# A change to a kernel

A Trainium2 kernel in raw Bass. Each change is traced through the code before it is run; then its result is given, and at the end why.

## The inputs

From the reference program:

~~~python
kernel_name = 'mk_flamingo_gated_d2_seqx_r8_daa9d4'
~~~

The reference program's inputs, by name, type and shape:

~~~text
x: float32 [16, 64, 256]
ctx_2048: float32 [16, 64, 256]
g_xattn: float32 [2]
g_ffn: float32 [2]
L0_xattn_ln_w: float32 [256]
L0_xattn_ln_b: float32 [256]
L0_xattn_wq: float32 [2048, 256]
L0_xattn_wq_scale: float32 []
L0_xattn_q_in_scale: float32 [256]
L0_xattn_wqx: float32 [2048, 256]
L0_xattn_wqx_scale: float32 []
L0_xattn_qx_in_scale: float32 [256]
L0_xattn_wk: float32 [1024, 256]
L0_xattn_wk_scale: float32 []
L0_xattn_k_in_scale: float32 [256]
L0_xattn_wv: float32 [1024, 256]
L0_xattn_wv_scale: float32 []
L0_xattn_v_in_scale: float32 [256]
L0_xattn_w_kv_x: float32 [2048, 256]
L0_xattn_qln_w: float32 [128]
L0_xattn_qln_b: float32 [128]
L0_xattn_kln_w: float32 [128]
L0_xattn_kln_b: float32 [128]
L0_xattn_qxln_w: float32 [128]
L0_xattn_qxln_b: float32 [128]
L0_xattn_kxln_w: float32 [128]
L0_xattn_kxln_b: float32 [128]
L0_xattn_wproj: float32 [256, 4096]
L0_xattn_proj_w_scale: float32 []
L0_xattn_proj_in_scale: float32 []
L0_xattn_proj_smooth: float32 [4096]
L0_ffn_router_w: float32 [32, 256]
L0_ffn_w_gate: float32 [32, 256, 96]
L0_ffn_w_up: float32 [32, 256, 96]
L0_ffn_w_down: float32 [32, 96, 256]
L1_xattn_gamma: float32 []
L1_ffn_gate_W_packed: int32 [2048, 128]
L1_ffn_gate_scales: float32 [2048, 8]
L1_ffn_up_W_packed: int32 [2048, 128]
L1_ffn_up_scales: float32 [2048, 8]
L1_ffn_down_W_packed: int32 [256, 1024]
L1_ffn_down_scales: float32 [256, 64]
~~~

## The kernel

This version passes the check below. Parts that the changes do not touch are left out, as marked.

~~~python
from contextlib import ExitStack
import numpy as np
import concourse.bass as bass
from concourse import mybir
ALU = mybir.AluOpType
ACT = mybir.ActivationFunctionType
AX = mybir.AxisListType
F32 = mybir.dt.float32
F32R = mybir.dt.float32r
BF16 = mybir.dt.bfloat16
U16 = mybir.dt.uint16
FP8 = mybir.dt.float8e4
I32 = mybir.dt.int32
P = 128
BATCH, SEQ, HID = 16, 64, 256
TOKENS = BATCH * SEQ
TILES = TOKENS // P
CH = HID // P
# ... lines 19 to 25 left out
EXPERTS, EXPERT_ROWS = 32, 96
# ... lines 27 to 30 left out
def keep_busy(nc, k, bank, count):
    for _ in range(count):
        nc.tensor.matmul(k.ps[:, bank, :].rearrange("p (r n) -> p r n", r=4), k.ident[:],
                         k.ident[:].unsqueeze(1).broadcast_to([P, 4, P]), start=True, stop=True)
# ... lines 35 to 63 left out
def gated_attention(nc, k, a):
    x, ident, vec, ps = k.x, k.ident, k.vec, k.ps
    with ExitStack() as st:
        sb = lambda name, shape, dt: st.enter_context(nc.sbuf_tensor(name, shape, dt))
# ... lines 68 to 107 left out
        names = ("x_in0", "x_in1", "c_in", "v_in", "ident_in", "stats_done", "row_std_done", "row_normed", "c_high",
                 "c_low", "params_ready", "rows_turned", "affine_done", "scaled", "x_round", "quantised",
                 "w_in", "wp_in", "wt_summed", "wt_centred", "wt_hi_done", "wt_lo_done", "wp_hi_done", "wp_lo_done",
                 "proj_ready", "sq_done", "rstd_step", "rstd_ready", "normed", "v_copied", "tq_ready", "tk_ready",
# ... lines 112 to 116 left out
        PROJ, S_BANK, PT_BANK, CAT_BANK = 0, 4, 5, 6
# ... lines 118 to 154 left out
        def _(pe):
            mm = nc.tensor.matmul
            def project(h, i):
# ... lines 158 to 169 left out
                for bank, col, width, kind, wcol in PRODUCTS[par]:
# ... lines 171 to 175 left out
                    for j, (c, left, w) in enumerate(steps):
                        last = mm(ps[:, first + bank, col:col + width], left[:, c, tokens], w[:, c, wcol:wcol + width],
                                  start=(j == 0), stop=(j == len(steps) - 1))
                last.then_inc(s["proj_ready"], 1)
            def turn_tile(h, i):
                n, bank = 4 * h + i, PROJ + 2 * (i % 2)
                pe.wait_ge(s["normed"], n + 1)
                for j in range(4):
                    last = nc.tensor.transpose(ps[:, bank, j * P:j * P + P], qn[:, i % 2, j, :], ident[:])
                last.then_inc(s["tq_ready"], 1)
                for j in range(2):
                    last = nc.tensor.transpose(ps[:, bank + 1, j * P:j * P + P], qn[:, i % 2, 4 + j, :], ident[:])
                last.then_inc(s["tk_ready"], 1)
            def scores(u, r):
# ... lines 190 to 196 left out
                for b in range(8):
                    batch = 8 * (u % 2) + b
                    for head in range(HPG):
                        last = mm(ps[SEQ * head:SEQ * head + SEQ, S_BANK, b * SEQ:b * SEQ + SEQ], qT[:, batch, HPG * r + head, :],
# ... lines 201 to 210 left out
            def values(u, r):
# ... lines 212 to 221 left out
                for pair in range(4):
                    for b in range(2):
                        rows = slice(64 * b, 64 * b + 64)
                        last = mm(ps[:, cat_bank(u, r) + b, pair * P:pair * P + P], v_rows[rows, u % 3, pair, col:col + HD],
# ... lines 226 to 228 left out
            def outputs(u):
                pe.wait_ge(s["catq_ready"], 2 * u + 2)
                pe.wait_ge(s["wp_lo_done"], u // 2 + 1)
                for j in range(2):
                    for q in range(2):
                        t = 2 * j + q
                        steps = [(f, w) for f in range(2 * HPG) for w in (wp_hi, wp_lo)]
                        for n, (f, w) in enumerate(steps):
                            last = mm(ps[:, out_bank(u) + j, q * HID:q * HID + HID],
# ... lines 238 to 240 left out
            def last_outputs(r):
# ... lines 242 to 246 left out
                for t in range(4):
                    steps = [(h, w) for h in range(HPG) for w in (wp_hi, wp_lo)]
                    for n, (h, w) in enumerate(steps):
                        last = mm(ps[:, LAST_BANKS[t], 0:HID], catq_of(LAST)[:, r, h, t * P:t * P + P], w[:, HPG * r + h, :],
# ... lines 251 to 305 left out
        def _(act):
# ... lines 307 to 318 left out
            def squares(h, i):
# ... lines 320 to 324 left out
                for j in range(6):
                    bank = PROJ + 2 * (i % 2) + j // 4
                    last = nc.scalar.activation(square[:, i % 2, j, :], ps[:, bank, (j % 4) * P:(j % 4) * P + P], ACT.Square,
# ... lines 328 to 355 left out
            def exponent(u, r):
                act.wait_ge(s["shifted"], 2 * u + r + 1)
                nc.scalar.activation(probs[:, r], probs[:, r], ACT.Exp, scale=float(HD) ** -0.5).then_inc(s["exp_done"], 1)
# ... lines 359 to 445 left out
        def _(pool):
            nc.gpsimd.memset(k.eps[:], EPS)
# ... lines 448 to 451 left out
            def rstd_of(h, i):
                n = 4 * h + i
                pool.wait_ge(s["sq_done"], n + 1)
                if n >= 2:
                    pool.wait_ge(s["normed"], n - 1)
                nc.gpsimd.tensor_tensor(rstd[:, i % 2, :], sumsq[:, i % 2, :], k.eps[:, 0:6], ALU.add
# ... lines 458 to 489 left out
        def _(dve):
# ... lines 491 to 513 left out
            def weights_low(g, c):
                dve.wait_ge(s["wt_hi_done"], CH * g + c + 1)
                for cols, kind in W_BLOCKS[g % 2]:
                    low, high = wt_lo[:, g % 2, c, cols], wt_hi[:, g % 2, c, cols].bitcast(F32)
                    if kind is None:
                        last = nc.vector.tensor_tensor(low, w_in[:, c, cols], high, ALU.subtract)
                    else:
                        last = nc.vector.scalar_tensor_tensor(low, w_in[:, c, cols], w_scale[:, CH * kind + c:CH * kind + c + 1], high,
# ... lines 522 to 527 left out
            def normalise(h, i):
                n, bank = 4 * h + i, PROJ + 2 * (i % 2)
# ... lines 530 to 533 left out
                both = ps[:, bank:bank + 2, :].rearrange("p b (h d) -> p (b h) d", d=HD)
                nc.vector.tensor_tensor(qn[:, i % 2], both[:, 0:6], rstd[:, i % 2].unsqueeze(2).broadcast_to([P, 6, HD]), ALU.mult
                                        ).then_inc(s["normed"], 1)
# ... lines 537 to 575 left out
            def add_to_rows(first, count):
                rows = x[:, first:first + count, :].rearrange("p t o -> p (t o)")
                nc.vector.scalar_tensor_tensor(rows, acc[:, first:first + count, :].rearrange("p t o -> p (t o)"), out_scale[:, 0:1],
# ... lines 579 to 673 left out
class TurnedNorm:
    def __init__(self, nc, k, st, name, interleaved):
        sb = lambda n, shape, dt: st.enter_context(nc.sbuf_tensor(name + n, shape, dt))
# ... lines 677 to 682 left out
        self.stats_done, self.rstd_step, self.normed, self.turned, self.high, self.low = [
# ... lines 684 to 688 left out
    def vector_rows(self, dve, halves=(0, 1)):
        row_scale(self.nc, dve, self.k.x, self.h, self.mv, self.rstd, self.rstd_step, 0, self.normed, halves)
    def vector_low(self, dve):
        nc, k = self.nc, self.k
        for j in range(2 * CH):
# ... lines 694 to 696 left out
            nc.vector.tensor_tensor(k.hT_lo[:, c, cols], k.ps[:, j, :], k.hT_hi[:, c, cols].bitcast(F32), ALU.subtract
                                    ).then_inc(self.low, 1)
    def tensor(self, pe):
        nc, k = self.nc, self.k
        for j in range(2 * CH):
            half, c = divmod(j, CH)
            if self.interleaved and j == CH:
                keep_busy(nc, k, 7, 2)
            pe.wait_ge(self.normed, 4 * half + 4)
# ... lines 706 to 719 left out
class Context:
    def __init__(self, nc, k, a, st):
        sb = lambda n, shape, dt: st.enter_context(nc.sbuf_tensor("context_" + n, shape, dt))
# ... lines 723 to 728 left out
        self.spread = sb("spread", [P, 4, P], F32R)
# ... lines 730 to 735 left out
        self.rows_in, self.spread_arrived, self.minus_arrived, self.turned_in, self.high, self.zeroed = [
            st.enter_context(nc.semaphore("context_" + n))
            for n in ("rows_in", "spread_arrived", "minus_arrived", "turned_in", "high", "zeroed")]
    def sync(self, sp):
        a = self.a
        sp.dma_start(self.rows[:], a["ctx"].rearrange("b s d -> (b s) d").rearrange("(n p) d -> p n d", p=P)).then_inc(self.rows_in, 16)
        sp.dma_start(self.spread_in[:], a["spread"]).then_inc(self.spread_arrived, 16)
# ... lines 743 to 747 left out
    def scalar_constants(self, act):
        act.wait_ge(self.spread_arrived, 16)
        self.nc.scalar.copy(self.spread[:], self.spread_in[:])
# ... lines 751 to 776 left out
def split_low(nc, split, rows, first, last, done, pars=(0, 1)):
    for par in pars:
        pairs = split[:].rearrange("p (n b) f -> p n b f", b=2)[:, first:last, par]
        low = nc.vector.tensor_tensor(pairs[64:128], rows[64 * par:64 * par + 64, first:last], pairs[0:64].bitcast(F32), ALU.subtract)
        if done is not None:
            low.then_inc(done, 1)
class Router:
    def __init__(self, nc, k, a, st):
        sb = lambda n, shape, dt: st.enter_context(nc.sbuf_tensor("route_" + n, shape, dt))
# ... lines 786 to 798 left out
        self.merge_in, self.merged, self.by_expert_ready, self.rows_stored = [
            st.enter_context(nc.semaphore("route_" + n)) for n in ("merge_in", "merged", "by_expert_ready", "rows_stored")]
# ... lines 801 to 846 left out
    def scalar_exponent(self, act):
        act.wait_ge(self.shifted, 1)
        self.nc.scalar.activation(self.probs[:], self.probs[:], ACT.Exp).then_inc(self.exp_done, 1)
# ... lines 850 to 889 left out
class FourBitWeights:
    WALL = 6 * 2 * P
    def __init__(self, nc, k, a, st):
        sb = lambda n, shape, dt: st.enter_context(nc.sbuf_tensor("ffn_" + n, shape, dt))
# ... lines 894 to 899 left out
        self.spread = sb("spread", [P, 3, HID], U16)
# ... lines 901 to 905 left out
        self.turn = TurnedNorm(nc, k, st, "ffn_", interleaved=True)
# ... lines 907 to 911 left out
    def unpack(self, dve, j, b, step, free):
        nc, s, base = self.nc, self.s, 4 * (2 * j + b)
        if step == 0:
# ... lines 915 to 918 left out
            nc.vector.scalar_tensor_tensor(self.spread[:], c, 4, c, ALU.logical_shift_left, ALU.bitwise_or).then_inc(s["unpack"], 1)
        elif step == 1:
            dve.wait_ge(s["unpack"], base + 1)
            nc.vector.tensor_scalar(self.mag[:], self.spread[:], 2, 0x1C1C, ALU.logical_shift_left, ALU.bitwise_and).then_inc(s["unpack"], 1)
        elif step == 2:
            dve.wait_ge(s["unpack"], base + 1)
            nc.vector.tensor_scalar(self.sign[:], self.spread[:], 4, 0x8080, ALU.logical_shift_left, ALU.bitwise_and).then_inc(s["unpack"], 1)
# ... lines 926 to 937 left out
    def vector_stats_ahead(self, dve, x_done):
        dve.wait_ge(x_done, TILES // 2)
        self.turn.vector_stats(dve, halves=(0,))
    def vector_ahead(self, dve, x_done):
        nc, turn, half = self.nc, self.turn, TILES // 2
        turn.vector_rows(dve, halves=(0,))
        dve.wait_ge(x_done, TILES - 1)
        for n in range(half, TILES - 1):
            nc.vector.bn_stats(turn.stats[:, n, :], turn.k.x[:, n, :]).then_inc(turn.stats_done, 1)
        for n in range(half, TILES - 1):
            dve.wait_ge(turn.stats_done, 2 * half + n - half + 1)
            nc.vector.bn_aggr(turn.mv[:, n, :], turn.stats[:, n, :]).then_inc(turn.stats_done, 1)
    def vector_last_stats(self, dve):
        nc, turn, n = self.nc, self.turn, TILES - 1
        nc.vector.bn_stats(turn.stats[:, n, :], turn.k.x[:, n, :]).then_inc(turn.stats_done, 1)
        dve.wait_ge(turn.stats_done, 2 * TILES - 1)
        nc.vector.bn_aggr(turn.mv[:, n, :], turn.stats[:, n, :]).then_inc(turn.stats_done, 1)
# ... lines 955 to 974 left out
    def gpsimd_ahead(self, pool):
        self.turn.gpsimd(pool, halves=(0,))
def gated_mlp(nc, k, a, name, moe, gain):
    NBLK = 3 if moe else 2
# ... lines 979 to 981 left out
    ps, x, ident = k.ps, k.x, k.ident
    func = ACT.Silu if moe else ACT.Gelu_apprx_tanh
    G_BANK, U_BANK, R_BANK, OUT = 0, 1, 2, 4
    with ExitStack() as st:
        sb = lambda n, shape, dt: st.enter_context(nc.sbuf_tensor(name + n, shape, dt))
        sem = lambda n: st.enter_context(nc.semaphore(name + n))
        if moe:
# ... lines 989 to 996 left out
        act_g = sb("act_g", [P, 2, 512], F32)
        inner = sb("inner", [P, 2, 512], F32)
        in_hi = sb("in_hi", [P, 2, 512], F32R)
        in_lo = sb("in_lo", [P, 2, 512], F32R)
        outT = sb("outT", [P, CH, TOKENS], F32)
        turn = TurnedNorm(nc, k, st, name, interleaved=False) if moe else k.ffn.turn
        router = Router(nc, k, a, st) if moe else None
        s = {n: sem(n) for n in ("pick_in", "shares_in0", "shares_in1", "zeroed", "g_ready", "act_done", "u_ready",
                                 "gated", "r_ready", "inner_done", "in_hi_done", "in_lo_done", "d_done", "out_copied", "turned", "x_updated", "stored")}
        s.update({n: sem(n) for n in ("w_in0", "w_in1", "w_hi_done", "w_lo_done")} if moe else k.ffn.s)
        block = st.enter_context(nc.Block())
        used = "gated" if moe else "inner_done"
        def picked(j, b):
            return isinstance(j, int) and (j, b) == (0, 0)
        @block.sync
        def _(sp):
            def load(j, b, free):
                if free:
                    sp.wait_ge(s["w_lo_done" if moe else "w_ready"], 2 * j + b - 1)
                if moe:
                    sp.dma_start(w_all[:, b, :], a["experts"][2 * j + b]).then_inc(s[f"w_in{b}"], 16)
                else:
                    k.ffn.load(sp, j, b)
            def load_shares(j, b, blk, free):
                n = NBLK * b + blk
                if free:
                    sp.wait_ge(s["inner_done"], 2 * NBLK * 2 * j + 2 * n - 2)
                row = 0
                while row < P:
                    expert, skip = divmod(P * blk + row, EXPERT_ROWS)
                    count = min(EXPERT_ROWS - skip, P - row)
                    e = 4 * (2 * j + b) + expert
                    sp.dma_start(shares[row:row + count, n % 2, :], router.stored_rows[bass.ds(e, 1), :].broadcast_to([count, TOKENS])
                                 ).then_inc(s[f"shares_in{n % 2}"], 16)
                    row += count
            if moe:
                router.sync(sp)
                load(0, 0, False)
                sp.dma_start(pick[:], a["pick"]).then_inc(s["pick_in"], 16)
                load(0, 1, False)
                k.context.sync(sp)
                load(1, 0, True)
                router.sync_store(sp)
                load_shares(0, 1, 0, False)
                load_shares(0, 1, 1, False)
                load_shares(0, 1, 2, True)
                def step(j, more):
                    load(j, 1, True)
                    for blk in range(NBLK):
                        load_shares(j, 0, blk, True)
                    if more:
                        load(j + 1, 0, True)
                    for blk in range(NBLK):
                        load_shares(j, 1, blk, True)
                with sp.Fori(1, STEPS // 2 - 1) as j:
                    step(j, True)
                step(STEPS // 2 - 1, False)
            else:
                with sp.Fori(1, STEPS // 2) as j:
                    load(j, 0, True)
                    load(j, 1, True)
            if not moe:
                out_rows = k.out.rearrange("b s d -> (b s) d").rearrange("(n p) d -> p n d", p=P)
                for q in range(TILES // 2):
                    sp.wait_ge(s["x_updated"], q + 1)
                    sp.dma_start(out_rows[:, 2 * q:2 * q + 2, :], x[:, 2 * q:2 * q + 2, :]).then_inc(s["stored"], 16)
                sp.wait_ge(s["stored"], 16 * (TILES // 2))
        @block.gpsimd
        def _(pool):
            nc.gpsimd.memset(zero[:], 0.0).then_inc(s["zeroed"], 1)
            def low(j, b, free):
                pool.wait_ge(s["w_hi_done"], 2 * j + b + 1)
                for piece in range(0, WALL, LOW_PIECE):
                    cols = slice(piece, piece + LOW_PIECE)
                    last = nc.gpsimd.tensor_tensor(w_lo[:, b, cols], w_all[:, b, cols], w_hi[:, b, cols].bitcast(F32), ALU.subtract)
                last.then_inc(s["w_lo_done"], 1)
            if moe:
                turn.gpsimd(pool)
                low(0, 0, False)
                low(0, 1, False)
# ... lines 1077 to 1082 stand in the diff
                low(j, 1, True)
# ... lines 1084 to 1090 stand in the diff
                mm(ps[:, OUT + o, :], zero[:, 0:P], zero[:], start=True, stop=False, skip_group_check=True)
# ... lines 1092 to 1097 stand in the diff
                    if not first:
                        pe.wait_ge(s[sem_free], v)
                    steps = [(c, w, h) for c in range(CH) for w, h in ((w_hi, k.hT_hi), (w_lo, k.hT_hi), (w_hi, k.hT_lo))]
                    for n, (c, w, h) in enumerate(steps):
                        col = base + c * WG + blk * P
                        last = mm(ps[:, bank, :], w[:, b, col:col + P], h[:, c, tokens], start=(n == 0), stop=(n == len(steps) - 1))
                    last.then_inc(s[sem_ready], 1)
                if moe and picked(j, b):
                    if first:
                        pe.wait_ge(s["pick_in"], 16)
                        router.tensor_turn(pe)
                        pe.wait_ge(router.rw_copied, 1)
                    else:
                        pe.wait_ge(s["inner_done"], v)
                    mm(ps[:, R_BANK, :], pick[:, blk * P:blk * P + P], k.rwT[:, tokens], start=True, stop=True
                       ).then_inc(s["r_ready"], 1)
                    if first:
                        router.tensor_merge(pe)
            def down(j, b, blk, half):
                v = 2 * NBLK * (2 * j + b) + 2 * blk + half
                pe.wait_ge(s["in_lo_done"], v + 1)
                for o in range(CH):
                    for w, h in ((w_hi, in_hi), (w_lo, in_hi), (w_hi, in_lo)):
                        col = 2 * CH * WG + blk * HID + o * P
                        last = mm(ps[:, OUT + 2 * o + half, :], w[:, b, col:col + P], h[:, half, :],
                                  start=False, stop=False, skip_group_check=True)
                last.then_inc(s["d_done"], 1)
            def steps(j, first):
                for b in range(2):
                    for blk in range(NBLK):
                        for half in range(2):
                            n = (b * NBLK + blk) * 2 + half
                            half_block(j, b, blk, half, first=first and n == 0)
                            if n > 0:
# ... lines 1132 to 1138 stand in the diff
            with pe.Fori(1, STEPS // 2) as j:
                steps(j, False)
            down(STEPS // 2 - 1, 1, NBLK - 1, 1)
            for j in range(2 * CH):
                half, o = divmod(j, CH)
                pe.wait_ge(s["out_copied"], j + 1)
                for t in range(4 * half, 4 * half + 4):
                    bank = t // 2
                    last = nc.tensor.transpose(ps[:, bank, (t % 2) * HID + o * P:(t % 2) * HID + o * P + P],
                                               outT[:, o, t * P:t * P + P], ident[:])
                    if o == CH - 1 and t % 2:
                        last.then_inc(s["turned"], 1)
        @block.scalar
        def _(act):
            def high(j, b, free):
                if moe:
                    act.wait_ge(s[f"w_in{b}"], 16 * (j + 1))
                else:
                    act.wait_ge(s["w_ready"], 2 * j + b + 1)
                if free:
                    act.wait_ge(s["d_done"], 2 * NBLK * (2 * j + b - 1))
                nc.scalar.copy(w_hi[:, b, :], w_all[:, b, :]).then_inc(s["w_hi_done"], 1)
            def unit(j, b, blk, half, first):
                v = 2 * NBLK * (2 * j + b) + 2 * blk + half
                act.wait_ge(s["g_ready"], v + 1)
                if not first:
                    act.wait_ge(s[used], v - 1)
                nc.scalar.activation(act_g[:, half, :], ps[:, G_BANK, :], func).then_inc(s["act_done"], 1)
            def inner_high(j, b, blk, half, first):
                v = 2 * NBLK * (2 * j + b) + 2 * blk + half
                act.wait_ge(s["inner_done"], v + 1)
                if not first:
                    act.wait_ge(s["d_done"], v - 1)
                nc.scalar.copy(in_hi[:, half, :], inner[:, half, :]).then_inc(s["in_hi_done"], 1)
            def steps(j, first):
                for b in range(2):
                    for blk in range(NBLK):
                        for half in range(2):
                            n = (b * NBLK + blk) * 2 + half
                            if n > 0:
                                inner_high(j, (n - 1) // (2 * NBLK), (n - 1) // 2 % NBLK, (n - 1) % 2, first and n < 3)
                            elif not first:
                                inner_high(j - 1, 1, NBLK - 1, 1, False)
                            unit(j, b, blk, half, first and n < 2)
                            if moe and first and n == 0:
                                router.scalar_copy(act)
                                router.scalar_by_expert(act)
                            if n == 1 and (moe or not first):
                                high(j, 1, not first)
                            if moe and first and n in (2, 4):
                                k.context.scalar(act, n // 2 - 1)
                            if moe and first and n == 6:
                                k.context.scalar_constants(act)
                            if moe and first and n == 8:
                                k.context.scalar_values(act)
                            if n == 2 * NBLK + 1 and not (isinstance(j, int) and j == STEPS // 2 - 1):
                                high(j + 1, 0, True)
            if moe:
                turn.scalar(act)
                high(0, 0, False)
                router.scalar_quarters(act)
                router.scalar_exponent(act)
            else:
                turn.scalar(act)
            steps(0, True)
            with act.Fori(1, STEPS // 2 - 1) as j:
                steps(j, False)
            steps(STEPS // 2 - 1, False)
            inner_high(STEPS // 2 - 1, 1, NBLK - 1, 1, False)
            for j in range(2 * CH):
                half, o = divmod(j, CH)
                if o == 0:
                    act.wait_ge(s["d_done"], 2 * NBLK * STEPS - 1 + half)
                nc.scalar.copy(outT[:, o, half * 512:half * 512 + 512], ps[:, OUT + 2 * o + half, :]).then_inc(s["out_copied"], 1)
        @block.vector
        def _(dve):
            def unit(j, b, blk, half, first):
                v = 2 * NBLK * (2 * j + b) + 2 * blk + half
                dve.wait_ge(s["act_done"], v + 1)
                dve.wait_ge(s["u_ready"], v + 1)
                if not first:
                    dve.wait_ge(s["in_lo_done"], v - 1)
                if moe:
                    nc.vector.tensor_tensor(act_g[:, half, :], act_g[:, half, :], ps[:, U_BANK, :], ALU.mult).then_inc(s["gated"], 1)
                    dve.wait_ge(s["gated"], v + 1)
                    if picked(j, b):
                        dve.wait_ge(s["r_ready"], v + 1)
                        share = ps[:, R_BANK, :]
                    else:
                        n = NBLK * b + blk
                        dve.wait_ge(s[f"shares_in{n % 2}"], 32 * (NBLK * j + n // 2 + 1 - (2 if n % 2 == 0 else 1)))
                        share = shares[:, n % 2, half * 512:half * 512 + 512]
                    nc.vector.tensor_tensor(inner[:, half, :], act_g[:, half, :], share, ALU.mult).then_inc(s["inner_done"], 1)
                else:
                    nc.vector.tensor_tensor(inner[:, half, :], act_g[:, half, :], ps[:, U_BANK, :], ALU.mult).then_inc(s["inner_done"], 1)
                dve.wait_ge(s["in_hi_done"], v + 1)
                nc.vector.tensor_tensor(in_lo[:, half, :], inner[:, half, :], in_hi[:, half, :].bitcast(F32), ALU.subtract
                                        ).then_inc(s["in_lo_done"], 1)
            def steps(j, first):
                for b in range(2):
                    for blk in range(NBLK):
                        for half in range(2):
                            n = (b * NBLK + blk) * 2 + half
                            unit(j, b, blk, half, first and n < 2)
                            if moe and first and n in (4, 8):
                                k.context.vector(dve, n // 4 - 1)
                            if not moe and not (isinstance(j, int) and j == STEPS // 2 - 1) and n % (2 * NBLK) > 0:
                                for step in range(2 * (n % (2 * NBLK)) - 2, 2 * (n % (2 * NBLK))):
                                    k.ffn.unpack(dve, j + 1, b, step, True)
            if moe:
                turn.vector_stats(dve)
                router.vector_ident(dve)
                k.context.vector_gain(dve)
                turn.vector_rows(dve)
                turn.vector_low(dve)
                router.vector_choose(dve)
            else:
                k.ffn.vector_last_stats(dve)
                turn.vector_rows(dve, halves=(1,))
                turn.vector_low(dve)
            steps(0, True)
            with dve.Fori(1, STEPS // 2 - 1) as j:
                steps(j, False)
            steps(STEPS // 2 - 1, False)
            for q in range(TILES // 2):
                dve.wait_ge(s["turned"], q + 1)
                rows = x[:, 2 * q:2 * q + 2, :].rearrange("p t o -> p (t o)")
                nc.vector.scalar_tensor_tensor(rows, ps[:, q, :], k.gain[:, gain:gain + 1], rows, ALU.mult, ALU.add
                                               ).then_inc(s["x_updated"], 1)
def mixture_of_experts(nc, k, a):
    k.context_stack = ExitStack()
    k.context = Context(nc, k, a, k.context_stack)
    with ExitStack() as st:
        sb = lambda n, shape, dt: st.enter_context(nc.sbuf_tensor("moe_" + n, shape, dt))
        k.hT_hi = sb("hT_hi", [P, CH, TOKENS], F32R)
        k.hT_lo = sb("hT_lo", [P, CH, TOKENS], F32R)
        k.rwT = sb("rwT", [3 * EXPERTS, TOKENS], BF16)
        gated_mlp(nc, k, a, "moe_", moe=True, gain=2)
def nvfp4_mlp(nc, k, a):
    with ExitStack() as st:
        sb = lambda n, shape, dt: st.enter_context(nc.sbuf_tensor("ffn_" + n, shape, dt))
        k.hT_hi = sb("hT_hi", [P, CH, TOKENS], F32R)
        k.hT_lo = sb("hT_lo", [P, CH, TOKENS], F32R)
        gated_mlp(nc, k, a, "ffn_", moe=False, gain=3)
    k.late_stack.close()
    k.context_stack.close()
def channel_attention(nc, k, a):
    x, ident, vec, ps = k.x, k.ident, k.vec, k.ps
    k.late_stack = ExitStack()
    k.ffn = FourBitWeights(nc, k, a, k.late_stack)
    with ExitStack() as st:
        sb = lambda name, shape, dt: st.enter_context(nc.sbuf_tensor("ca_" + name, shape, dt))
        sem = lambda name: st.enter_context(nc.semaphore("ca_" + name))
        h = sb("h", [P, TILES, HID], F32)
        stats = sb("stats", [P, TILES, 6], F32)
        mv = sb("mv", [P, TILES, 2], F32)
        rstd = sb("rstd", [P, TILES], F32)
        split = sb("split", [P, BATCH, HID], F32R)
        c_split, cT = k.context.split, k.context.turned
        spread, minus, mx, vmask = k.context.spread, k.context.minus, k.context.mx, k.context.vmask
        qk_rows = sb("qk_rows", [P, 3, 2, 2, HID], F32R)
        mT = sb("mT", [P, 2, HID], F32R)
        probs = sb("probs", [P, C_HEADS, 512], F32)
        turned = sb("turned", [P, 2, HID], F32)
# ... lines 1303 to 1308 stand in the diff
        A_BANK, B_BANK, OUT_BANK = 0, 4, 7
        PAIRS = C_HEADS // 2
        FIRST_TILES = 2
        block = st.enter_context(nc.Block())
        def a_use(b, what):
            return (PAIRS + 1) * b + what
        TURN = PAIRS
        b_use = {}
        for b, group in ((0, 0), (0, 1), (1, 0), (1, 1)):
            b_use["rows", b, group] = len(b_use)
        for b in range(BATCH):
            for kind, what in (("rows", 0), ("head", 0), ("head", 1), ("head", 2), ("head", 3), ("head", 4), ("head", 5),
                               ("rows", 1), ("head", 6), ("head", 7)):
                if kind == "head":
                    b_use[kind, b, what] = len(b_use)
                elif b + 2 < BATCH:
                    b_use[kind, b + 2, what] = len(b_use)
        def cut(head):
            group, j = divmod(head, C_GROUP)
            return group, slice(C_ROWS * j, C_ROWS * j + C_ROWS)
        def scale_rows(engine, b, t):
            to, rows = slice(64 * (b % 2), 64 * (b % 2) + 64), slice(64 * t, 64 * t + 64)
            dst = weighed[to, :].rearrange("p (b r t d) -> p t b r d", r=2, t=2, d=C_DIM)[:, t]
            src = turned[rows, b % 2].rearrange("p (b h r d) -> p h b r d", h=2, r=2, d=C_DIM)[:, 0]
            return engine.tensor_tensor(dst, src, inv[rows, b % 2].unsqueeze(3).broadcast_to([64, HID // 32, 2, C_DIM]), ALU.mult)
        @block.sync
        def _(sp):
            k.ffn.load(sp, 0, 0)
            k.ffn.load(sp, 0, 1)
        @block.tensor
        def _(pe):
            mm = nc.tensor.matmul
            def replicate(b, group):
                n = b_use["rows", b, group]
                if n >= 3:
                    pe.wait_ge(s["b_taken"], n - 2)
                if 2 <= b < 2 * FIRST_TILES and group == 0:
                    pe.wait_ge(s["h_low"], b // 2 * 2 + 2)
                elif b >= 2 * FIRST_TILES and group == 0 and b % 4 == 0:
                    pe.wait_ge(s["rest_low"], b // 2)
                for which, src in enumerate((split, c_split)):
                    last = mm(ps[:, B_BANK + n % 3, which * HID:which * HID + HID], spread[:, 2 * group + which, :], src[:, b, :],
                              start=True, stop=True)
                last.then_inc(s["b_ready"], 1)
            def row_scores(b, pair):
                n = a_use(b, pair)
                if pair % 2 == 0:
                    pe.wait_ge(s["b_taken"], b_use["rows", b, pair // 2] + 1)
                if n >= 2:
                    pe.wait_ge(s["a_taken"], n - 1)
                for qt in range(CH):
                    for e in range(2):
                        group, rows = cut(2 * pair + e)
                        last = mm(ps[:, A_BANK + 2 * (n % 2) + e, qt * HID:qt * HID + HID], qk_rows[rows, b % 3, group, 0, qt * P:qt * P + P],
                                  qk_rows[rows, b % 3, group, 1, :], start=True, stop=True)
                last.then_inc(s["a_ready"], 1)
            def turn_maxima(b):
                n = a_use(b, TURN)
                pe.wait_ge(s["a_taken"], n)
                for qt in range(CH):
                    last = nc.tensor.transpose(ps[:, A_BANK + 2 * (n % 2), qt * P:qt * P + P], mx[:, qt, :], ident[:])
                last.then_inc(s["a_ready"], 1)
            def column_scores(b, pair):
                n = b_use["head", b, 2 * pair]
                if pair == 0:
                    pe.wait_ge(s["a_taken"], a_use(b, TURN) + 1)
                for e in range(2):
                    pe.wait_ge(s["b_taken"], n + e - 2)
                    group, rows = cut(2 * pair + e)
                    mm(ps[:, B_BANK + (n + e) % 3, :].rearrange("p (c n) -> p c n", c=CH), minus[rows, group, :],
                       mT[rows, b % 2, :].unsqueeze(1).broadcast_to([C_ROWS, CH, HID]), start=True, stop=False)
                for c in range(CH):
                    for e in range(2):
                        group, rows = cut(2 * pair + e)
                        last = mm(ps[:, B_BANK + (n + e) % 3, c * HID:c * HID + HID], qk_rows[rows, b % 3, group, 1, c * P:c * P + P],
                                  qk_rows[rows, b % 3, group, 0, :], start=False, stop=(c == CH - 1))
                        if c == CH - 1:
                            last.then_inc(s["b_ready"], 1)
            def spare(count):
                for _ in range(count):
                    mm(ps[:, OUT_BANK, HID:2 * HID], spread[:, 0, :], c_split[:, 0, :], start=False, stop=False, skip_group_check=True)
            def weigh(b, turn):
                pe.wait_ge(s["b_taken"], b_use["head", b, 4 * turn + 3] + 1)
                if turn == 0:
                    pe.wait_ge(s["values_set"], b + 1)
                    if b > 0:
                        pe.wait_ge(s["out_taken"], b)
                for c in range(CH):
                    for quarter in range(4):
                        t, e = divmod(quarter, 2)
                        last = mm(ps[32 * quarter:32 * quarter + 32, OUT_BANK, 0:HID], vmask[:, b % 2, c, 2 * turn + t + 4 * e, :],
                                  probs[:, 4 * turn + quarter, c * HID:c * HID + HID],
                                  start=(turn == 0 and c == 0), stop=(turn == 1 and c == CH - 1))
                last.then_inc(s["pv_done"], 1)
            keep_busy(nc, k, OUT_BANK, 8)
            pe.wait_ge(s["h_low"], 2)
            replicate(0, 0)
            replicate(0, 1)
            row_scores(0, 0)
            replicate(1, 0)
            row_scores(0, 1)
            replicate(1, 1)
            for pair in range(2, PAIRS):
                row_scores(0, pair)
                spare(5)
            turn_maxima(0)
            row_scores(1, 0)
            for b in range(BATCH):
                if b + 2 < BATCH:
                    replicate(b + 2, 0)
                if b + 1 < BATCH:
                    row_scores(b + 1, 1)
                column_scores(b, 0)
                if b > 0:
                    weigh(b - 1, 1)
                else:
                    spare(4)
                if b + 1 < BATCH:
                    row_scores(b + 1, 2)
                if b == 0:
                    spare(4)
                column_scores(b, 1)
                if b == 0:
                    spare(4)
                if b + 1 < BATCH:
                    row_scores(b + 1, 3)
                column_scores(b, 2)
                if b + 2 < BATCH:
                    replicate(b + 2, 1)
                weigh(b, 0)
                if b == 0:
                    spare(6)
                column_scores(b, 3)
                if b + 1 < BATCH:
                    turn_maxima(b + 1)
# ... lines 1444 to 1449 stand in the diff
                n = b_use["rows", b, group]
                act.wait_ge(s["b_ready"], n + 1)
                nc.scalar.copy(qk_rows[:, b % 3, group].rearrange("p w n -> p (w n)"), ps[:, B_BANK + n % 3, :]).then_inc(s["b_taken"], 1)
            def exponent(b, head):
                n = b_use["head", b, head]
                act.wait_ge(s["b_ready"], n + 1)
                if b > 0 and head % 4 == 0:
                    act.wait_ge(s["pv_done"], 2 * (b - 1) + head // 4 + 1)
                nc.scalar.activation(probs[:, head, :], ps[:, B_BANK + n % 3, :], ACT.Exp, scale=float(C_DIM) ** -0.5
                                     ).then_inc(s["b_taken"], 1)
            for t in range(FIRST_TILES):
                act.wait_ge(s["row_normed"], t + 1)
                split_high(nc.scalar.copy, split, h, t, t + 1, s["h_high"])
# ... lines 1463 to 1468 stand in the diff
                for head in range(6):
                    exponent(b, head)
                if b + 2 < BATCH:
                    take_rows(b + 2, 1)
                for head in range(6, C_HEADS):
                    exponent(b, head)
            k.ffn.scalar_ahead(act)
        @block.gpsimd
        def _(pool):
            def values(b):
                if b >= 2:
                    pool.wait_ge(s["pv_done"], 2 * (b - 1))
                flat = vmask[:, b % 2].rearrange("p c h m -> p c (h m)")
                for head in range(C_HEADS):
                    col = head * C_ROWS + head // 2 % 2 * C_DIM
                    src = cT[:, :, 64 * b + head * C_DIM:64 * b + head * C_DIM + C_DIM]
                    last = nc.gpsimd.tensor_copy(flat[:, :, col:col + C_DIM], src)
                last.then_inc(s["values_set"], 1)
            def scale_values(b):
                pool.wait_ge(s["inverted"], b + 1)
                pool.wait_ge(s["values_set"], min(b + 3, BATCH))
                if b >= 2:
                    pool.wait_ge(s["turned_back"], b // 2)
                for t in range(2):
                    scale_rows(nc.gpsimd, b, t).then_inc(s["scaled"], 1)
                    pool.wait_ge(s["scaled"], 2 * b + t + 1)
            def add_values(i):
                pool.wait_ge(s["turned_back"], i + 1)
                nc.gpsimd.tensor_tensor(x[:, i, :], x[:, i, :], part[:], ALU.add).then_inc(s["weighed"], 1)
                pool.wait_ge(s["weighed"], i + 1)
            row_rstd(nc, pool, mv, rstd, k.half_neg, s["stats_done"], 0, s["rstd_step"], 0)
            pool.wait_ge(k.context.values_scaled, 1)
            values(0)
            values(1)
            pool.wait_ge(s["row_normed"], TILES)
            for par in range(2):
                pool.wait_ge(*((s["values_set"], 2) if par == 0 else (s["rest_high"], 1)))
                dst = split[0:64].rearrange("p (n b) f -> p n b f", b=2)[:, FIRST_TILES:TILES, par]
                nc.gpsimd.tensor_copy(dst, h[64 * par:64 * par + 64, FIRST_TILES:TILES]).then_inc(s["rest_high"], 1)
            pool.wait_ge(s["rest_high"], 2)
            for b in range(2, BATCH):
                values(b)
                if b > 2 and b % 2 == 0:
                    add_values(b // 2 - 2)
                scale_values(b - 2)
                if 9 <= b <= 10:
                    k.ffn.gpsimd_high(pool, range(2 * (b - 9), 2 * (b - 9) + 2))
                if 11 <= b <= 12:
                    k.ffn.gpsimd_low(pool, range(2 * (b - 11), 2 * (b - 11) + 2))
            add_values(TILES - 2)
            scale_values(BATCH - 2)
            k.ffn.gpsimd_ahead(pool)
        @block.vector
        def _(dve):
            def maxima(b, pair):
                n = a_use(b, pair)
                dve.wait_ge(s["a_ready"], n + 1)
                group, j = divmod(2 * pair, C_GROUP)
                dst = mx[:].rearrange("p q (j r) -> p j q r", j=C_GROUP)[:, j:j + 2, :, group]
                bank = A_BANK + 2 * (n % 2)
                nc.vector.tensor_reduce(dst, ps[:, bank:bank + 2, :].rearrange("p e (q l) -> p e q l", q=CH), AX.X, ALU.max
                                        ).then_inc(s["a_taken"], 1)
            def take_maxima(b):
                n = a_use(b, TURN)
                dve.wait_ge(s["a_ready"], n + 1)
                nc.vector.tensor_copy(mT[:, b % 2], ps[:, A_BANK + 2 * (n % 2), 0:HID]).then_inc(s["a_taken"], 1)
            def turn_values(b):
                dve.wait_ge(s["pv_done"], 2 * (b + 1))
                if b >= 2:
                    dve.wait_ge(s["scaled"], 2 * (b - 1))
                nc.vector.transpose(turned[:, b % 2], ps[:, OUT_BANK, 0:HID]).then_inc(s["out_taken"], 1)
            def invert(b):
                dve.wait_ge(s["out_taken"], b + 1)
                nc.vector.reciprocal(inv[:, b % 2], turned[:, b % 2].rearrange("p (b r) -> p b r", r=32)[:, :, 2 * C_DIM:2 * C_DIM + 2]
                                     ).then_inc(s["inverted"], 1)
            def last_scale(b):
                dve.wait_ge(s["inverted"], b + 1)
                for t in range(2):
                    scale_rows(nc.vector, b, t).then_inc(s["scaled"], 1)
            def turn_back(i):
# ... lines 1549 to 1594 left out
def build(nc, a, out, stages):
    k = Core()
    k.out = out
    with ExitStack() as ctx:
        sb = lambda name, shape, dt: ctx.enter_context(nc.sbuf_tensor(name, shape, dt))
# ... lines 1600 to 1603 left out
        k.eps = sb("eps", [P, 8], F32)
        k.half_neg = sb("half_neg", [P, 8], F32)
        k.ps = ctx.enter_context(nc.psum_tensor("ps", [P, 8, 512], F32))
# ... lines 1607 to 1620 left out
def lay_out(inputs):
# ... lines 1622 to 1632 left out
    spread = np.zeros((P, 2, 2, P), np.float32)
    for group in range(2):
        for which, low in enumerate((product % 2, product // 2)):
            source = 64 * low + (2 * group + head // 2 + C_GROUP * (head % 2)) * C_DIM + channel
            spread[source, group, which, row] = 1.0
    arrays["spread"] = spread.reshape(P, 4, P)
# ... lines 1639 to 1669 left out
~~~

## The check

Each version is built for the chip and then run in the instruction-level simulator with its race detector on. The run must end, and the outputs must be finite and agree with the reference within bounds. A version can fail by a data race, a semaphore race, a deadlock, NaN or inf, wrong values, a read of memory that it has not written, or a refusal by the build. The simulator fills memory that was never written with NaN and refuses most reads of bytes that still belong to an earlier tile.

## Change 1, to the kernel above

~~~diff
--- before.py
+++ after.py
@@ -1077,6 +1077,7 @@
                 k.context.gpsimd(pool)
             else:
                 turn.gpsimd(pool, halves=(1,))
+                pool.wait_ge(turn.normed, TILES)
                 low(0, 1, False)
             with pool.Fori(1, STEPS // 2) as j:
                 low(j, 0, True)
@@ -1084,7 +1085,8 @@
         @block.tensor
         def _(pe):
             mm = nc.tensor.matmul
-            keep_busy(nc, k, G_BANK, 5 if moe else 2)
+            if moe:
+                keep_busy(nc, k, G_BANK, 5)
             turn.tensor(pe)
             pe.wait_ge(s["zeroed"], 1)
             for o in range(2 * CH):
@@ -1092,6 +1094,8 @@
             def half_block(j, b, blk, half, first=False):
                 v = 2 * NBLK * (2 * j + b) + 2 * blk + half
                 tokens = slice(half * 512, half * 512 + 512)
+                if not moe and isinstance(j, int) and v == 1:
+                    pe.wait_ge(turn.low, 2 * CH)
                 if blk == 0 and half == 0:
                     pe.wait_ge(s["w_lo_done"], 2 * j + b + 1)
                 for sem_free, sem_ready, bank, base in (("act_done", "g_ready", G_BANK, 0), (used, "u_ready", U_BANK, CH * WG)):
@@ -1132,7 +1136,7 @@
                                 down(j, (n - 1) // (2 * NBLK), (n - 1) // 2 % NBLK, (n - 1) % 2)
                             elif not first:
                                 down(j - 1, 1, NBLK - 1, 1)
-            pe.wait_ge(turn.low, 2 * CH)
+            pe.wait_ge(turn.low, 2 * CH if moe else CH)
             if moe:
                 router.tensor_logits(pe)
             steps(0, True)
@@ -1303,6 +1307,7 @@
         inv = sb("inv", [P, 2, HID // 32, 2], F32)
         weighed = sb("weighed", [P, HID], F32)
         part = sb("part", [P, HID], F32)
+        table = sb("table", [P, 1], F32)
         s = {n: sem(n) for n in ("stats_done", "rstd_step", "row_normed", "h_high", "rest_high", "h_low", "rest_low",
                                  "a_ready", "a_taken", "b_ready", "b_taken", "pv_done", "values_set",
                                  "out_taken", "inverted", "scaled", "turned_back", "weighed")}
@@ -1444,6 +1449,7 @@
                 if b + 2 < BATCH:
                     row_scores(b + 2, 0)
             weigh(BATCH - 1, 1)
+            spare(20)
         @block.scalar
         def _(act):
             def take_rows(b, group):
@@ -1463,6 +1469,7 @@
             for b in range(2):
                 for group in range(2):
                     take_rows(b, group)
+            nc.scalar.activation(table[:], k.eps[:, 0:1], ACT.Exp)
             for b in range(BATCH):
                 if b + 2 < BATCH:
                     take_rows(b + 2, 0)
~~~

### Trace

1. The diff, hunk by hunk.
- H1: Pool, ffn branch, gains `pool.wait_ge(turn.normed, TILES)` before `low(0, 1, False)`.
- H2: `keep_busy` on G_BANK (bank 0) is removed for ffn.
- H3: PE waits `turn.low >= 2 * CH` = 4 at v == 1, ffn only.
- H4: the PE wait before `steps(0, True)` drops from 4 to CH = 2 for ffn. This touches `turn.low`, banks 0 to 3 and hT_hi/hT_lo.
- H5: new SBUF tile `table` [P, 1].
- H6: `spare(20)` after `weigh(BATCH - 1, 1)`, into OUT_BANK 7, columns 256:512.
- H7: an ACT Exp from `k.eps[:, 0:1]` into `table`.

2. H1: can `turn.normed` reach 8? PE already waits `pe.wait_ge(self.normed, 4 * half + 4)`, which is 8 for half 1. DVE raises it in `turn.vector_rows(dve, halves=(1,))`, ahead of `steps`, the first place that could need `w_lo_done`. No cycle forms.

3. H2: `keep_busy` holds only matmuls with no wait or increment, so no ordering leaves with it.

4. H4 and H3: `vector_low` reads `k.ps[:, j, :]` for j = 0..3 and increments `low` once each. `divmod(j, CH)` maps j = 0, 1 to half 0 and j = 2, 3 to half 1.
- v = 0 writes banks 0 and 1 and reads hT tokens 0:512. `low >= 2` covers DVE's reads of both banks and half 0 of hT_lo.
- Each subtraction reads hT_hi; its wait on the scalar copy is in lines 694 to 696, left out.
- v = 1 (j = 0, b = 0, blk = 0, half = 1) reads tokens 512:1024 after `low >= 4`. Inside `Fori`, j is not an int, so the wait is emitted only once.
- Can v = 0 in banks 0 and 1 meet DVE in banks 2 and 3? These are different banks. R_BANK 2 is written only under `moe and picked`, and the down sums go to banks 4 to 7. The new v == 1 wait closes the half-1 read.

5. H5 and H7: `k.eps` is set by `nc.gpsimd.memset(k.eps[:], EPS)` in the attention block, an earlier stage, so the bytes are written. `table` has one writer and no reader. SBUF to SBUF fp32 is legal on ACT. Its neighbours are `take_rows` copies that touch `qk_rows` and banks 4 to 6, which it does not share.

6. H6, the writer: `spare` issues `mm(ps[:, OUT_BANK, HID:2 * HID], ..., start=False, ...)` on all 128 partitions, so all four quadrants of bank 7. It has no wait and no increment.

7. H6, the reader: `turn_values(b)` waits `pv_done >= 2 * (b + 1)` and then runs `nc.vector.transpose(turned[:, b % 2], ps[:, OUT_BANK, 0:HID])`. Each `weigh` adds 1 to `pv_done`. For b = 15 the threshold is 32, reached by the last matmul of `weigh(15, 1)`. The calls to `turn_values` are in lines 1549 to 1594, left out. `weigh` waits `out_taken >= b` and `last_scale` needs `inverted`, so bank 7 is read once per batch, the last batch included.

8. Are the 20 matmuls ordered against that read? The increment to 32 releases DVE at the point where PE moves on to the spares. `out_taken` reaches 16 only when the transpose ends, and PE's last wait on it is `out_taken >= 15` in `weigh(15, 0)`. Nothing orders them either way. The columns differ, 256:512 against 0:256. The Trainium skill, "PSUM — Partial Sum Buffer", states that a TensorE write and a VectorE read in one bank and quadrant collide even on disjoint columns, and that PSUM must be guarded by bank.

9. Do the existing spares show that this sharing is harmless? Their positions say otherwise.
- `spare(5)` in the prologue and the three `spare(4)` calls under b == 0 come before any `pv_done`.
- `spare(6)` follows `weigh(0, 0)`, with `pv_done` = 1.
- `turn_values(0)` needs 2, given by `weigh(0, 1)` in trip b = 1. The Trainium skill, "TensorE: Matmul & The Clock Gate", states that matmuls complete in program order, so all earlier spares end before that increment.
`spare(20)` is the first spare with a DVE read of bank 7 open beside it.

10. Weighing. H1 to H5 and H7 close on printed lines. H6 leaves a TensorE write and a VectorE read of bank 7 with no semaphore between them on any schedule, in the channel-attention stage, before the ffn changes run. The values in columns 0:256 are not altered by the flags, since `start=False` clears no bits. The expected first failure is a PSUM bank conflict reported as a data race.

Verdict before the run: it fails with a data race (chance of passing: 10 in 100).

### Result

The version failed with a data race.

~~~text
PsumBankConflict: PSUM bank conflict (core 0): DVE READ(ps) and the earlier PE WRITE(ps) both use PSUM bank 7, partitions 0-31, and nothing orders them: the earlier instruction is PE instruction #4498 and engine DVE is only synchronized with PE instructions through #4479.
Prior Instruction I-9174 :  PE Matmult out=[dt.float32@ps_set+3840:[[4096, 128], [1, 256]]] in=[dt.float32r@context_split_set:[[4096, 128], [1, 256]], dt.float32r@context_spread_set:[[512, 128], [1, 128]]] start_tensor_calc=False stop_tensor_calc=False tile_size=(128, 128) tile_position=(0, 0) 
Current Instruction I-10192 : DVE StreamTranspose wait:S[ca_scaled]>=28 out=[dt.float32@ca_turned_set+256:[[512, 128], [1, 256]]] in=[dt.float32@ps_set+3584:[[4096, 128], [1, 256]]]  update:S[ca_out_taken]++1
~~~

## Trying a fix

Steps 6 to 8 found it. `S[ca_scaled]>=28` is `2 * (b - 1)` at b = 15, so the DVE transpose is `turn_values(15)`; PE #4498 is a `spare(20)` matmul, beyond #4479. The extra matmuls need a bank already released: `A_BANK`, whose last reads `column_scores(15, 0)` has waited for.

~~~diff
--- before.py
+++ after.py
@@ -1390,7 +1390,7 @@
                         if c == CH - 1:
                             last.then_inc(s["b_ready"], 1)
-            def spare(count):
+            def spare(count, bank=OUT_BANK):
                 for _ in range(count):
-                    mm(ps[:, OUT_BANK, HID:2 * HID], spread[:, 0, :], c_split[:, 0, :], start=False, stop=False, skip_group_check=True)
+                    mm(ps[:, bank, HID:2 * HID], spread[:, 0, :], c_split[:, 0, :], start=False, stop=False, skip_group_check=True)
             def weigh(b, turn):
                 pe.wait_ge(s["b_taken"], b_use["head", b, 4 * turn + 3] + 1)
@@ -1450,5 +1450,5 @@
                     row_scores(b + 2, 0)
             weigh(BATCH - 1, 1)
-            spare(20)
+            spare(20, A_BANK)
         @block.scalar
         def _(act):
~~~

The twenty matmuls go to bank 0. PE has waited for `a_taken` to reach `a_use(15, TURN) + 1` = 80, which covers every printed DVE read of the score banks. Columns 256:512 there hold finite scores that nobody needs again. The left-out `turn_back` could read a score bank, which is unlikely. The ffn stage's shortened `turn.low` wait and the new `table` are now reached for the first time and could hide a second fault. Chance of passing: 88 in 100.

The patched version passed the check.

The run confirms that the bank 0 matmuls meet no conflict in the simulator; the patched version was not run on a chip. The patch cures the fault, adds no wait and keeps all twenty matmuls. The forecast says that "the new `table` are now reached for the first time"; the failing run had already passed that activation, which precedes every `exponent`. `turn_back` was a guess at left-out lines. The other hunks were not tested alone.

## Why change 1 failed

The rule comes from the Trainium skill, "PSUM — Partial Sum Buffer": a TensorE write and a VectorE read in one bank and quadrant at the same time collide even on disjoint columns. Before the change, every spare preceded `weigh(0, 1)`, whose increment releases the first transpose out of bank 7.

On a chip, an overlap would raise `PSUM_COLLISION` and could give the transpose wrong data (not run).

The trace in hindsight. The trace's forecast of a data race was right, and step 8 decided it. One sentence is false: step 10 says that H1 to H5 and H7 close on printed lines, though steps 4 and 5 lean on lines left out. Step 7 inferred the last `turn_values` call from left-out lines, and the message confirms it: `S[ca_scaled]>=28` gives b = 15, and `ca_turned_set+256` is the second half of `turned`. Step 4 rested on left-out waits in `vector_low`, and step 5 on an unprinted stage order. The patched version keeps those hunks unchanged and passed, which settles both doubts for the simulator only.

To carry over. When filler matmuls are added after a matmul whose increment releases another engine's PSUM read, check which bank they write. Unused columns of the bank being read are not safe in the quadrants that the fillers write. Each read there by another engine must be ordered before the fillers, for example by a wait on PE or the barrier at a Block's end, or after them, for example by the increment of a later PE matmul that the reader waits for.
